# A change to a kernel

A Trainium2 kernel in raw Bass for eight cores. Each change is traced through the code before it is run; then its result is given, and at the end why.

## The inputs

From the reference program:

~~~python
kernel_name = 'mk_metaformer_d1_conv_nhwc512_r4_8652d1'
~~~

The reference program's inputs, by name, type and shape, before any split over the cores:

~~~text
x: float32 [32, 56, 56, 128]
L0_conv_w1: float32 [1, 1, 128, 64]
L0_conv_g1: float32 [64]
L0_conv_b1: float32 [64]
L0_conv_m1: float32 [64]
L0_conv_v1: float32 [64]
L0_conv_w2: float32 [3, 3, 2, 64]
L0_conv_g2: float32 [64]
L0_conv_b2: float32 [64]
L0_conv_m2: float32 [64]
L0_conv_v2: float32 [64]
L0_conv_w3: float32 [1, 1, 64, 128]
L0_conv_g3: float32 [128]
L0_conv_b3: float32 [128]
L0_conv_m3: float32 [128]
L0_conv_v3: float32 [128]
L0_ffn_Wa: float32 [3, 40, 40]
L0_ffn_ba: float32 [3, 40]
L0_ffn_Ws: float32 [3, 40, 40]
L0_ffn_bs: float32 [3, 40]
~~~

## The kernel

This version passes the check below. Parts that the changes do not touch are left out, as marked.

~~~python
from contextlib import ExitStack
import numpy as np
import concourse.bass as bass
from concourse import mybir
F32 = mybir.dt.float32
BF16 = mybir.dt.bfloat16
ALU = mybir.AluOpType
ACT = mybir.ActivationFunctionType
AX_X = mybir.AxisListType.X
P = 128
CORES = 8
BATCH_ALL, HEIGHT, WIDTH, C = 32, 56, 56, 128
BATCH = BATCH_ALL // CORES
CM = 64
HALF = CM // 2
PAIRS = BATCH // 2
NJ, NQ = 7, 8
NPAIR = (NJ + 1) // 2
NK, NO = 4, 2
RING = HEIGHT // (NK * NO)
GROUPS = PAIRS * RING
NT = NJ * P
NH = NT // NO
WPAD = 2
WROW = NJ * NQ * 2
WSLOT = WPAD + WROW
WLEN = RING * NK * WSLOT + 2 * WPAD
WIN_ROWS = (1, 2, 0, 3)
GE = 40
UNITS = 3
U0 = GE + 1
U1 = GE + 2
FW = 32
FB = UNITS * FW
NB = 3
NOUT = 6
H1_COL = (0, 3 * P, 2 * P)
YROWS = 32
YSTEP = 11
NIBBLE = 16
BN_EPS = 0.001
LN1_EPS, LN2_EPS = 1e-6, 1e-5
ROUND = float(2 ** 23)
BIG = float(2 ** 100)
F_NIB, F_HI, F_MID, F_LO, F_ONE, F_OFF = 0, 9, 15, 19, 21, 24
BEHIND = 5
ACT_TILES, ACT_FIRST, FIRST = 3, 2, 5
LAST_FREE = 3
FIRST_TILES = 4
WARM = 8
KEEP_WARM = 5
STEPS = GROUPS + 12
FILLED, FEATURED, DRAINS, LAST_ROWS, LAST_CONV = 6, 9, 14, 17, 19
N_VAR = 1
N_LN = N_VAR + 4
N_RS = 3
N_FEAT = 17
F_READ = 5
N_PICK = 2
N_POST = 8
K_ID, K_W16, K_IOTA, K_EPS, K_NHALF, K_PART = 0, 128, 176, 192, 206, 207
K_END = K_PART + 3
E_BN = K_END
E_W1 = E_BN + 4 * 4
EARLY = E_W1 + CM
# ... lines 66 to 70 left out
LATE = L_L2 + (2 * NB - 1) * YROWS
def build(nc, x, early, late, out):
    ctx = ExitStack()
    with ctx:
        def sb(name, shape, dt=F32):
            return ctx.enter_context(nc.sbuf_tensor(name, shape, dt))
        def sem(name):
            return ctx.enter_context(nc.semaphore(name))
# ... lines 79 to 85 left out
        l0_raw = late_sb[0:FB, L_L0:L_L1]
        l1_sb = late_sb[0:UNITS * U0, L_L1:L_L2].rearrange("p (s n) -> p s n", s=2)
        l2_sb = late_sb[0:UNITS * U1, L_L2:LATE].rearrange("p (b n) -> p b n", n=YROWS)
        warm = sb("warm", [P, 1])
        bn_scale = sb("bn_scale", [P, 4])
# ... lines 91 to 130 left out
        ft_sb = sb("ft_sb", [FB, 2, NB * P], BF16)
        h0_sb = sb("h0_sb", [UNITS * U0, 3, 4 * P])
        h1_sb = sb("h1_sb", [UNITS * U1, 5 * P])
        yt_sb = sb("yt_sb", [NB * YROWS, P])
        both = sb("both", [P, 2, NJ, 3, 2])
        ysel = sb("ysel", [P, 2, NJ, 3])
# ... lines 137 to 141 left out
        pt = ctx.enter_context(nc.psum_tensor("pt", [P, 1024], F32))
        p3 = ctx.enter_context(nc.psum_tensor("p3", [P, 1024], F32))
        p1 = ctx.enter_context(nc.psum_tensor("p1", [P, 512], F32))
        p2 = ctx.enter_context(nc.psum_tensor("p2", [P, 512], F32))
        ph0 = ctx.enter_context(nc.psum_tensor("ph0", [P, 512], F32))
        pm = ctx.enter_context(nc.psum_tensor("pm", [P, 512], F32))
        pyt = p1[0:NB * YROWS, 0:P]
        py = pt[:, NT:NT + NB * YROWS]
        early_loaded = sem("early_loaded")
        late_loaded = sem("late_loaded")
# ... lines 152 to 171 left out
        h2_ready = sem("h2_ready")
        c3_psum = sem("c3_psum")
        x1_steps = sem("x1_steps")
        feat_steps = sem("feat_steps")
        ft_psum = sem("ft_psum")
        ft_ready = sem("ft_ready")
        h0_psum = sem("h0_psum")
        h0_ready = sem("h0_ready")
        h1_psum = sem("h1_psum")
        h1_ready = sem("h1_ready")
        yt_psum = sem("yt_psum")
        yt_ready = sem("yt_ready")
        y_psum = sem("y_psum")
        base_ready = sem("base_ready")
        z_act_ready = sem("z_act_ready")
        pick_steps = sem("pick_steps")
        post_steps = [sem(f"post_steps{n}") for n in range(2)]
        BN3_DIAG = 3
        CONV3_SETUP = BN3_DIAG + 1 + 2 * NO
        N_SETUP = CONV3_SETUP + 9 + UNITS + 2
        N_BN = 5
        N_CLEARED = 7
        BN_SCALE1, BN_SCALE2, BN_SCALE3 = 0, 2, 3
        def at(g, count, stage, *part):
            if 0 <= g < count:
                stage(g, *part)
        def act_tiles(g):
            return ACT_FIRST if 1 <= g < FIRST else ACT_TILES
        def feature_rows(g):
            return (p2 if g >= GROUPS - LAST_FREE else ph0)[0:FB, 0:NB * P // 2].bitcast(BF16)
        def layer0_bank(g, c):
            if c == 2 and g == GROUPS - 1:
                return p3[:, 0:512]
            return p3[:, 512:1024] if c == 1 and g >= GROUPS - LAST_FREE else ph0
        def layer1_rows(c):
            bank, first, n = ((p1, 0, 2 * P), (pm, 2 * P, 2 * P), (pm, P, P))[c]
            return bank[0:UNITS * U1, first:first + n]
        with nc.Block() as block:
            @block.sync
            def _(sp):
                def load(g):
                    pair, v = divmod(g, RING)
                    if g >= RING:
                        sp.wait_ge(x1_steps, 2 * (g - RING + 1))
                    if g == 0:
                        sp.dma_start(x_sb[:, v, 0:FIRST_TILES].rearrange("p j c -> p (j c)"), x[g, :, 0:C * FIRST_TILES]).then_inc(x_begun, 16)
                        sp.dma_start(x_sb[:, v, FIRST_TILES:NJ].rearrange("p j c -> p (j c)"), x[g, :, C * FIRST_TILES:NT]).then_inc(x_loaded[v], 16)
                        return
                    if g == 1:
                        sp.wait_ge(x_begun, 16)
                    elif g < 5:
                        sp.wait_ge(x_loaded[g - 2], 16)
                    if g == 4:
                        sp.dma_start(late_sb[:], late).then_inc(late_loaded, 16)
                    sp.dma_start(x_sb[:, v].rearrange("p j c -> p (j c)"), x[g]).then_inc(x_loaded[v], 16)
                def copy_rows(g):
                    pair, v = divmod(g, RING)
                    sp.wait_ge(win_ready, 2 * g + 2)
                    k = NK * v
                    n = NK - 1 if v == RING - 1 else NK
                    sp.dma_start(win[CM:CM + HALF, :, WSLOT * (k + 1):WSLOT * (k + 1 + n)],
                                 win[HALF:CM, :, WSLOT * k:WSLOT * (k + n)]).then_inc(rows_copied[v], 16)
                    n = 1 if v == 0 else 0
                    sp.dma_start(win[CM + HALF:P, :, WSLOT * (k - 1 + n):WSLOT * (k + NK - 1)],
                                 win[0:HALF, :, WSLOT * (k + n):WSLOT * (k + NK)]).then_inc(rows_copied[v], 16)
                def store(g):
                    pair, v = divmod(g, RING)
                    sp.wait_ge(post_steps[g % 2], N_POST * (g // 2 + 1))
                    sp.dma_start(out[g], o_sb[:, v].rearrange("p j c -> p (j c)")).then_inc(out_stored[v], 16)
                for step in range(STEPS):
                    if step < FILLED:
                        at(step, GROUPS, load)
                        at(step - 4, GROUPS, copy_rows)
                    elif step < DRAINS:
                        at(step - 4, GROUPS, copy_rows)
                        at(step, GROUPS, load)
                        at(step - 11, GROUPS, store)
                    else:
                        at(step - 4, GROUPS, copy_rows)
                        at(step - 11, GROUPS, store)
                for v in range(RING):
                    sp.wait_ge(out_stored[v], 16 * PAIRS)
            @block.tensor
            def _(pe):
                def warm_up(_):
                    for n in range(WARM):
                        nc.tensor.matmul(pm[:].rearrange("p (n c) -> p n c", c=P), ones[:], ones[:, None, :].to_broadcast([P, 4, P]),
                                         start=True, stop=True)
                def keep_warm(_):
                    nc.tensor.matmul(pm[:, 0:2 * P].rearrange("p (n c) -> p n c", c=P), ones[:], ones[:, None, :].to_broadcast([P, 2, P]),
                                     start=True, stop=True)
                pe.wait_ge(rings_cleared, 1)
                warm_up(0)
                pe.wait_ge(early_loaded, 16)
                def spread_conv3(_):
                    pe.wait_ge(setup_steps, BN3_DIAG)
                    nc.tensor.matmul(p3[:, 0:2 * C], ones[:], diag[:], start=True, stop=True).then_inc(bn3_psum, 1)
                def transpose(g):
                    v = g % RING
                    pe.wait_ge(z_ready, g + 1)
                    pe.wait_ge(z_act_ready, g + 1)
                    if g >= 1:
                        pe.wait_ge(zt_ready, g)
                    shown = g - 8
                    if shown >= 0:
                        pe.wait_ge(pick_steps, N_PICK * shown + 1)
                    for j in range(NJ):
                        last = nc.tensor.transpose(pt[:, P * j:P * j + P], z_sb[:, v, j], ident)
                    last.then_inc(zt_psum, 1)
                def conv1(g):
# ... lines 282 to 285 left out
                    if g >= 6:
                        pe.wait_ge(h1_ready, 2 * (g - 6) + 1)
                    shown = min(g - 7, GROUPS - 1)
                    if shown >= 0:
                        pe.wait_ge(yt_ready, shown + 1)
                    for h in range(2):
                        for o in range(NO):
                            b = NO * h + o
                            last = nc.tensor.matmul(p1[32 * b:32 * b + 32, 0:NH].rearrange("p (j a) -> p j a", j=NJ),
                                                    w1_sb[:, HALF * h:HALF * h + HALF], zt_sb[:, v, :, 64 * o:64 * o + 64],
                                                    start=True, stop=True)
                    last.then_inc(c1_psum, 1)
                def conv2(g, dx):
                    pair, v = divmod(g, RING)
                    if dx == 0:
# ... lines 301 to 307 left out
                        if g >= 1:
                            pe.wait_ge(h2_ready, 2 * g)
                    first = WSLOT * NK * v + WPAD + 2 * dx
                    for h in range(2):
                        rows = win[:, h, first:first + NK * WSLOT].rearrange("p (k a) -> p k a", a=WSLOT)[:, :, 0:WROW]
                        for o in range(NO):
                            b = NO * o + h
                            last = nc.tensor.matmul(p2[32 * b:32 * b + 32, 0:NH].rearrange("p (k a) -> p k a", k=NK),
                                                    v2_sb[:, h, dx + 1, HALF * o:HALF * o + HALF], rows,
                                                    start=(dx == 0), stop=(dx == -1))
                    if dx == -1:
                        last.then_inc(c2_psum, 1)
                def conv3(g):
                    v = g % RING
                    pe.wait_ge(h2_ready, 2 * (g + 1))
                    if g == 0:
                        pe.wait_ge(setup_steps, CONV3_SETUP)
                    if g >= 1:
                        pe.wait_ge(x1_steps, 2 * g - 1)
                    for j in range(NJ):
                        for o in range(NO):
                            last = nc.tensor.matmul(p3[CM * o:CM * o + CM, P * j:P * j + P], h2_sb[:, j, o], w3_sb[:, o],
                                                    start=True, stop=True)
                    last.then_inc(c3_psum, 1)
                def features(g):
                    v = g % RING
                    pe.wait_ge(feat_steps, N_FEAT * (g + 1))
                    if g == 0:
                        pe.wait_ge(setup_steps, N_SETUP)
                    if g >= GROUPS - LAST_FREE:
                        pe.wait_ge(h2_ready, 2 * GROUPS)
                        pe.wait_ge(ft_ready, g)
                    elif g >= 1:
                        pe.wait_ge(h0_ready, 3 * g)
                    for b in range(NB):
                        last = nc.tensor.transpose(feature_rows(g)[:, P * b:P * b + P], feat[:, v, FB * b:FB * b + FB], ident_bf[:])
                    last.then_inc(ft_psum, 1)
                def cols(c):
                    return (0, 2 * P) if c < 2 else (2 * P, P)
                def layer0(g, c):
                    v = g % RING
                    if c == 0:
                        pe.wait_ge(ft_ready, g + 1)
                    if c > 0 and g >= GROUPS - LAST_FREE:
                        if c == 1 or g == GROUPS - 1:
                            pe.wait_ge(x1_steps, 2 * GROUPS - 1)
                        else:
                            pe.wait_ge(h0_ready, 3 * g + 1)
                    elif c > 0 or g >= 1:
                        pe.wait_ge(h0_ready, 3 * g + c)
                    lo, n = cols(c)
                    for p in range(2):
                        last = nc.tensor.matmul(layer0_bank(g, c)[0:UNITS * U0, n * p:n * p + n], l0_sb[:, c, p], ft_sb[:, g % 2, lo:lo + n],
                                                start=True, stop=True)
                    last.then_inc(h0_psum, 1)
                def layer1(g, c):
                    if c == 0 and g >= 1:
                        pe.wait_ge(yt_ready, g)
                    if c == 1 and g >= 1:
                        pe.wait_ge(h1_ready, 2 * g)
                    pe.wait_ge(h0_ready, 3 * g + c + 1)
                    lo, n = cols(c)
                    for p in range(2):
                        last = nc.tensor.matmul(layer1_rows(c), l1_sb[:, p], h0_sb[:, c, n * p:n * p + n],
                                                start=(p == 0), stop=(p == 1))
                    last.then_inc(h1_psum, 1)
                def layer2(g):
                    v = g % RING
                    pe.wait_ge(h1_ready, 2 * g + 2)
                    if g >= 1:
                        pe.wait_ge(yt_ready, g)
                    newest = min(g + 6, GROUPS - 1)
                    if newest >= 0:
                        pe.wait_ge(win_ready, 2 * (newest + 1))
                    for c, b in ((0, 0), (0, 1), (2, 2), (1, 0), (1, 1)):
                        w = l2_sb[:, 2 * b + (c if b < 2 else 0)]
                        last = nc.tensor.matmul(pyt[YROWS * b:YROWS * (b + 1)], w, h1_sb[:, H1_COL[c] + P * (b % 2):H1_COL[c] + P * (b % 2) + P],
                                                start=(c != 1), stop=(c != 0), skip_group_check=True)
                    last.then_inc(yt_psum, 1)
                def outputs(g):
                    v = g % RING
                    pe.wait_ge(yt_ready, g + 1)
                    if g >= 1:
                        pe.wait_ge(pick_steps, N_PICK * (g - 1) + 1)
                    t = min(g + 7, GROUPS - 1)
                    if t >= 0:
                        pe.wait_ge(zt_ready, t + 1)
                    nc.tensor.transpose(py, yt_sb[:], ident[0:NB * YROWS, 0:NB * YROWS]).then_inc(y_psum, 1)
                for step in range(STEPS):
                    if step < FILLED:
                        at(step - 2, GROUPS, transpose)
                        at(step - 5, GROUPS, conv2, 0)
                        at(step - 5, GROUPS, conv2, 1)
                        at(step - 3, 1, spread_conv3)
                        at(step - 5, GROUPS, conv2, -1)
                        at(step - 2, KEEP_WARM, keep_warm)
                        at(step - 2, GROUPS, conv1)
                        at(step - 2, KEEP_WARM - 2, keep_warm)
                        at(step - 5, GROUPS, conv3)
                    elif step < LAST_ROWS:
                        at(step - 8, GROUPS, features)
# ... lines 409 to 412 left out
                        at(step - 5, GROUPS, conv2, -1)
                        at(step - 9, GROUPS, layer2)
                        at(step - 2, GROUPS, transpose)
                        at(step - 2, KEEP_WARM, keep_warm)
# ... lines 417 to 419 left out
                        at(step - 8, GROUPS, layer0, 1)
                        at(step - 8, GROUPS, layer1, 0)
                        at(step - 8, GROUPS, layer0, 2)
                        at(step - 8, GROUPS, layer1, 1)
                        if step < LAST_ROWS - 1:
                            at(step - 8, GROUPS, layer1, 2)
                    elif step < LAST_CONV:
                        at(step - 8, GROUPS, features)
                        at(step - 5, GROUPS, conv2, 0)
                        at(step - 5, GROUPS, conv2, 1)
                        at(step - 5, GROUPS, conv2, -1)
                        at(step - 9, GROUPS, layer1, 2)
                        at(step - 8, GROUPS, layer0, 0)
                        at(step - 5, GROUPS, conv3)
                        at(step - 9, GROUPS, layer2)
                        at(step - 8, GROUPS, layer0, 1)
                        at(step - 8, GROUPS, layer1, 0)
                        at(step - 9, GROUPS, outputs)
                        at(step - 8, GROUPS, layer0, 2)
                        at(step - 8, GROUPS, layer1, 1)
                    elif step == LAST_CONV:
                        at(step - 8, GROUPS, features)
                        at(step - 9, GROUPS, layer1, 2)
                        at(step - 8, GROUPS, layer0, 0)
                        at(step - 8, GROUPS, layer0, 1)
                        at(step - 9, GROUPS, layer2)
                        at(step - 8, GROUPS, layer1, 0)
                        at(step - 9, GROUPS, outputs)
                        at(step - 8, GROUPS, layer0, 2)
                        at(step - 7, GROUPS, features)
                        at(step - 8, GROUPS, layer1, 1)
                    elif step == LAST_CONV + 1:
                        at(step - 8, GROUPS, layer0, 0)
                        at(step - 8, GROUPS, layer0, 1)
                        at(step - 9, GROUPS, layer1, 2)
                        at(step - 9, GROUPS, layer2)
                        at(step - 8, GROUPS, layer1, 0)
                        at(step - 8, GROUPS, layer0, 2)
                        at(step - 9, GROUPS, outputs)
                        at(step - 8, GROUPS, layer1, 1)
                    elif step == LAST_CONV + 2:
                        at(step - 8, GROUPS, features)
                        at(step - 9, GROUPS, layer1, 2)
                        at(step - 8, GROUPS, layer0, 0)
                        at(step - 8, GROUPS, layer0, 1)
                        at(step - 8, GROUPS, layer0, 2)
                        at(step - 9, GROUPS, layer2)
                        at(step - 8, GROUPS, layer1, 0)
                        at(step - 9, GROUPS, outputs)
                        at(step - 8, GROUPS, layer1, 1)
                    elif step == LAST_CONV + 3:
                        at(step - 9, GROUPS, layer1, 2)
                        at(step - 9, GROUPS, layer2)
                        at(step - 9, GROUPS, outputs)
            @block.scalar
            def _(act):
                act.dma_start(early_sb[:], early).then_inc(early_loaded, 16)
                act.wait_ge(warm_ready, 1)
                nc.scalar.activation(warm[:], warm[:], ACT.Sqrt)
                def zt_out(g):
                    v = g % RING
                    act.wait_ge(zt_psum, g + 1)
                    if g >= RING:
                        act.wait_ge(c1_psum, g - RING + 1)
                    nc.scalar.copy(zt_sb[:, v].rearrange("p j t -> p (j t)"), pt[:, 0:NT]).then_inc(zt_ready, 1)
                def win_out(g, h):
                    v = g % RING
                    if h == 0:
                        act.wait_ge(c1_psum, g + 1)
                        if g == 0:
                            act.wait_ge(bn_folded, N_BN)
                            act.wait_ge(rings_cleared, N_CLEARED)
                        if g >= RING - 1:
                            act.wait_ge(c2_psum, g - RING + 2)
                    block = slice(CM * h, CM * h + CM)
                    dst = win[0:CM, h, WSLOT * NK * v:WSLOT * NK * (v + 1)].rearrange("p (k a) -> p k a", a=WSLOT)[:, :, WPAD:]
                    nc.scalar.activation(dst, p1[block, 0:NH].rearrange("p (a k) -> p k a", k=NK), ACT.Relu,
                                         scale=bn_scale[block, BN_SCALE1 + h:BN_SCALE1 + h + 1],
                                         bias=bn_bias[block, BN_SCALE1 + h:BN_SCALE1 + h + 1]).then_inc(win_ready, 1)
                def h2_out(g):
                    v = g % RING
                    act.wait_ge(c2_psum, g + 1)
                    if g >= 1:
                        act.wait_ge(c3_psum, g)
                    for o in range(NO):
                        rows = slice(CM * o, CM * o + CM)
                        nc.scalar.activation(h2_sb[rows, :, o].rearrange("p j (a k) -> p j a k", k=NK),
                                             p2[rows, 0:NH].rearrange("p (k j a) -> p j a k", k=NK, j=NJ), ACT.Relu,
                                             scale=bn_scale[rows, BN_SCALE2:BN_SCALE2 + 1],
                                             bias=bn_bias[rows, BN_SCALE2:BN_SCALE2 + 1]).then_inc(h2_ready, 1)
                def normalise_act(g, part):
                    v = g % RING
                    if part == 0:
                        act.wait_ge(rs_steps, N_RS * (g + 1))
                        if g >= RING:
                            act.wait_ge(x1_steps, 2 * (g - RING + 1))
                    for j in range(act_tiles(g) - 1) if part == 0 else range(act_tiles(g) - 1, act_tiles(g)):
                        last = nc.scalar.activation(z_sb[:, v, j], x_sb[:, v, j], ACT.Identity,
                                                    scale=rs_sb[:, v, 0, j:j + 1], bias=rs_sb[:, v, 1, j:j + 1])
                    if part == 1:
                        last.then_inc(z_act_ready, 1)
                def ft_out(g):
                    v = g % RING
                    act.wait_ge(ft_psum, g + 1)
                    if g >= 2:
                        act.wait_ge(h0_psum, 3 * (g - 1))
                    nc.scalar.copy(ft_sb[:, g % 2], feature_rows(g)).then_inc(ft_ready, 1)
                def h0_out(g, c):
                    v = g % RING
                    n = 4 * P if c < 2 else 2 * P
                    act.wait_ge(h0_psum, 3 * g + c + 1)
                    if g >= 1:
                        act.wait_ge(h1_psum, 3 * (g - 1) + c + 1)
                    nc.scalar.activation(h0_sb[:, c, 0:n], layer0_bank(g, c)[0:UNITS * U0, 0:n], ACT.Relu).then_inc(h0_ready, 1)
                def h1_out(g, part):
                    bank, first, lo, n = ((p1, 0, 0, 2 * P), (pm, P, 2 * P, 3 * P))[part]
                    act.wait_ge(h1_psum, 3 * g + (1, 3)[part])
                    if g >= 1:
                        act.wait_ge(yt_psum, g)
                    nc.scalar.activation(h1_sb[:, lo:lo + n], bank[0:UNITS * U1, first:first + n], ACT.Relu).then_inc(h1_ready, 1)
                def yt_out(g):
                    v = g % RING
                    act.wait_ge(yt_psum, g + 1)
                    if g >= 1:
                        act.wait_ge(y_psum, g)
                    nc.scalar.copy(yt_sb[:], pyt).then_inc(yt_ready, 1)
                def roots(n):
                    w = n % RING
                    act.wait_ge(ln_steps, N_LN * n + N_VAR)
                    nc.scalar.activation(std[:], veps[:, w], ACT.Sqrt).then_inc(std_ready, 1)
                for step in range(STEPS):
                    if step < FILLED:
                        at(step - 2, GROUPS, normalise_act, 0)
                        at(step - 2, GROUPS, normalise_act, 1)
                        if step < FILLED - 1:
                            at(step - 1, GROUPS + BEHIND, roots)
                        at(step - 3, GROUPS, win_out, 0)
                        at(step - 3, GROUPS, win_out, 1)
                        at(step - 2, GROUPS, zt_out)
                        if step == FILLED - 1:
                            at(step - 1, GROUPS + BEHIND, roots)
                        at(step - 5, GROUPS, h2_out)
                    elif step < LAST_ROWS:
                        if step == FILLED:
                            at(step - 2, GROUPS, normalise_act, 0)
                        at(step - 8, GROUPS, ft_out)
                        at(step - 3, GROUPS, win_out, 0)
                        at(step - 3, GROUPS, win_out, 1)
                        at(step - 2, GROUPS, normalise_act, 1)
                        at(step - 5, GROUPS, h2_out)
                        at(step - 8, GROUPS, h0_out, 0)
                        at(step - 1, GROUPS + BEHIND, roots)
                        at(step - 2, GROUPS, zt_out)
                        at(step - 9, GROUPS, yt_out)
                        at(step - 8, GROUPS, h0_out, 1)
                        at(step - 8, GROUPS, h1_out, 0)
                        at(step - 8, GROUPS, h0_out, 2)
                        at(step - 1, GROUPS, normalise_act, 0)
                        if step < LAST_ROWS - 1:
                            at(step - 8, GROUPS, h1_out, 1)
                    elif step < LAST_CONV:
                        at(step - 8, GROUPS, ft_out)
                        at(step - 5, GROUPS, h2_out)
                        at(step - 9, GROUPS, h1_out, 1)
                        at(step - 8, GROUPS, h0_out, 0)
                        at(step - 1, GROUPS + BEHIND, roots)
                        at(step - 9, GROUPS, yt_out)
                        at(step - 8, GROUPS, h0_out, 1)
                        at(step - 8, GROUPS, h1_out, 0)
                        at(step - 8, GROUPS, h0_out, 2)
                    elif step == LAST_CONV:
                        at(step - 8, GROUPS, ft_out)
                        at(step - 9, GROUPS, h1_out, 1)
                        at(step - 8, GROUPS, h0_out, 0)
                        at(step - 8, GROUPS, h0_out, 1)
                        at(step - 9, GROUPS, yt_out)
                        at(step - 8, GROUPS, h1_out, 0)
                        at(step - 8, GROUPS, h0_out, 2)
                        at(step - 7, GROUPS, ft_out)
                    elif step == LAST_CONV + 1:
                        at(step - 2, GROUPS + BEHIND, roots)
                        at(step - 8, GROUPS, h0_out, 0)
                        at(step - 9, GROUPS, h1_out, 1)
                        at(step - 8, GROUPS, h0_out, 1)
                        at(step - 9, GROUPS, yt_out)
                        at(step - 8, GROUPS, h1_out, 0)
                        at(step - 8, GROUPS, h0_out, 2)
                    elif step == LAST_CONV + 2:
                        at(step - 8, GROUPS, ft_out)
                        at(step - 9, GROUPS, h1_out, 1)
                        at(step - 8, GROUPS, h0_out, 0)
                        at(step - 8, GROUPS, h0_out, 1)
                        at(step - 9, GROUPS, yt_out)
                        at(step - 8, GROUPS, h0_out, 2)
                        at(step - 8, GROUPS, h1_out, 0)
                    elif step == LAST_CONV + 3:
                        at(step - 9, GROUPS, h1_out, 1)
                        at(step - 9, GROUPS, yt_out)
            @block.gpsimd
            def _(pool):
                nc.gpsimd.memset(ones[:], 1.0).then_inc(rings_cleared, 1)
                pads = win[:, :, WSLOT:-WSLOT - 2 * WPAD].rearrange("p h (k a) -> p h k a", a=WSLOT)[:, :, :, 0:WPAD]
                nc.gpsimd.memset(pads, 0.0).then_inc(rings_cleared, 1)
                nc.gpsimd.memset(win[:, :, 0:WSLOT], 0.0).then_inc(rings_cleared, 1)
                nc.gpsimd.memset(win[:, :, -WSLOT - 2 * WPAD:], 0.0).then_inc(rings_cleared, 1)
                nc.gpsimd.memset(feat[:], 0.0).then_inc(rings_cleared, 1)
                nc.gpsimd.memset(h2_sb[:], 0.0).then_inc(rings_cleared, 1)
                nc.gpsimd.memset(l0_sb[:], 0.0).then_inc(rings_cleared, 1)
                pool.wait_ge(early_loaded, 16)
                gain, shift, mean, var = (bn_sb[:, n] for n in range(4))
                nc.gpsimd.tensor_scalar(bn_tmp[:], var, 1.0, BN_EPS, ALU.mult, ALU.add).then_inc(bn_folded, 1)
                pool.wait_ge(bn_folded, 1)
                nc.gpsimd.tensor_tensor(bn_bias[:], bn_tmp[:], neg_half.to_broadcast([P, 4]), ALU.pow).then_inc(bn_folded, 1)
                pool.wait_ge(bn_folded, 2)
                nc.gpsimd.tensor_tensor(bn_scale[:], bn_bias[:], gain, ALU.mult).then_inc(bn_folded, 1)
                pool.wait_ge(bn_folded, 3)
                nc.gpsimd.tensor_tensor(bn_tmp[:], bn_scale[:], mean, ALU.mult).then_inc(bn_folded, 1)
                pool.wait_ge(bn_folded, 4)
                nc.gpsimd.tensor_tensor(bn_bias[:], shift, bn_tmp[:], ALU.subtract).then_inc(bn_folded, 1)
                def scales(n):
                    w = n % RING
                    pool.wait_ge(ln_steps, N_LN * (n + 1))
                    nc.gpsimd.tensor_scalar(rs_sb[:, w, 3].rearrange("p (n j) -> p n j", n=2), stats[:, w, :, 0:NJ, 1], -1.0, 1.0,
                                            ALU.mult, ALU.mult).then_inc(rs_steps, 1)
                    nc.gpsimd.tensor_scalar(rs_sb[:, w, 2], rs_sb[:, w, 0], 1.0, 1.0, ALU.mult, ALU.add).then_inc(rs_steps, 1)
                    pool.wait_ge(rs_steps, N_RS * n + 1)
                    nc.gpsimd.tensor_tensor(rs_sb[:, w, 1], rs_sb[:, w, 0], rs_sb[:, w, 3], ALU.mult).then_inc(rs_steps, 1)
                def base_pool(g, part):
                    v = g % RING
                    w = (v + BEHIND) % RING
                    if part == 0:
                        pool.wait_ge(rs_steps, N_RS * (g + BEHIND + 1))
                        pool.wait_ge(feat_steps, N_FEAT * g + F_READ)
                    half = NJ // 2
                    for j in range(half) if part == 0 else range(half, NJ):
                        last = nc.gpsimd.tensor_scalar(o_sb[:, v, j], o_sb[:, v, j], rs_sb[:, w, 2, NJ + j:NJ + j + 1],
                                                       rs_sb[:, w, 1, NJ + j:NJ + j + 1], ALU.mult, ALU.add)
                    if part == 1:
                        last.then_inc(base_ready, 1)
                def normalise(g):
                    v = g % RING
                    pool.wait_ge(rs_steps, N_RS * (g + 1))
                    if g >= RING:
                        pool.wait_ge(x1_steps, 2 * (g - RING + 1))
                    pool.nop(nofuse=True)
                    for j in range(act_tiles(g), NJ):
                        last = nc.gpsimd.tensor_scalar(z_sb[:, v, j], x_sb[:, v, j], rs_sb[:, v, 0, j:j + 1],
                                                       rs_sb[:, v, 1, j:j + 1], ALU.mult, ALU.add)
                    last.then_inc(z_ready, 1)
                for step in range(STEPS):
# ... lines 670 to 677 left out
                    elif step == DRAINS:
# ... lines 679 to 681 left out
                        at(step - 7, GROUPS, base_pool, 1)
                    else:
                        at(step, GROUPS + BEHIND, scales)
                        if step < DRAINS + 3:
                            for part in range(2):
                                base_pool(2 * step - 22, part)
                            for part in range(2):
                                base_pool(2 * step - 21, part)
                        else:
                            at(step - 5, GROUPS, base_pool, 0)
                            at(step - 5, GROUPS, base_pool, 1)
            @block.vector
            def _(dve):
# ... lines 695 to 697 left out
                def fold_conv3(_):
                    dve.wait_ge(bn_folded, N_BN)
                    nc.vector.tensor_scalar(diag[:, 0:C], ident, bn_scale[:, BN_SCALE3:BN_SCALE3 + 1], None, ALU.mult).then_inc(setup_steps, 1)
                    nc.vector.tensor_scalar(diag[:, C:2 * C], ident, bn_bias[:, BN_SCALE3:BN_SCALE3 + 1], None, ALU.mult).then_inc(setup_steps, 1)
                def split_conv3(_):
                    k = BN3_DIAG
                    dve.wait_ge(late_loaded, 16)
                    dve.wait_ge(rings_cleared, N_CLEARED)
                    dve.wait_ge(bn3_psum, 1)
                    nc.vector.tensor_tensor(w3_sb[:], w3_raw[:, None, :].to_broadcast([P, NO, C]),
                                            p3[:, None, 0:C].to_broadcast([P, NO, C]), ALU.mult).then_inc(setup_steps, 1)
                    dve.wait_ge(setup_steps, k + 1)
                    for o in range(NO):
                        row = CM * (1 - o)
                        nc.vector.tensor_copy(w3_sb[row:row + 1, o], p3[row:row + 1, C:2 * C]).then_inc(setup_steps, 1)
                        nc.vector.memset(h2_sb[row:row + 1, :, o], 1.0).then_inc(setup_steps, 1)
                def split_layer0(_):
# ... lines 715 to 737 left out
                    to += [(0, l0_sb[0:FW, 2, :, U0 * a:U0 * a + U0], 2 * a, 2) for a in range(2)]
                    for row, dst, first, n in to:
                        rows, cols = slice(row, row + FW), slice(U0 * first, U0 * (first + n))
                        nc.vector.scalar_tensor_tensor(dst, part[rows, 2, cols].rearrange("p (s n) -> p s n", n=U0), pick[2][rows],
                                                       wide[rows, cols].rearrange("p (s n) -> p s n", n=U0),
                                                       ALU.mult, ALU.add).then_inc(setup_steps, 1)
                def pair_of(tiles, i):
                    if 2 * i + 1 < NJ:
                        return tiles[:, 2 * i:2 * i + 2].rearrange("p t c -> p c t")
                    return tiles[:, 2 * i, :, None].to_broadcast([P, C, 2])
                def stats1(g, i):
                    pair, v = divmod(g, RING)
                    if g == 0 and i == 0:
                        dve.wait_ge(x_begun, 16)
                    if i == (FIRST_TILES // 2 if g == 0 else 0):
                        dve.wait_ge(x_loaded[v], 16 * (pair + 1))
                    last = nc.vector.bn_stats(stats[:, v, 0, 2 * i:2 * i + 2].rearrange("p t s -> p (t s)"), pair_of(x_sb[:, v], i))
                    if i == NPAIR - 1:
                        last.then_inc(stats1_taken, 1)
                def stats2(g, i):
                    v = g % RING
                    if i == 0:
                        dve.wait_ge(x1_steps, 2 * (g + 1))
                    last = nc.vector.bn_stats(stats[:, (v + BEHIND) % RING, 1, 2 * i:2 * i + 2].rearrange("p t s -> p (t s)"),
                                              pair_of(o_sb[:, v], i))
                    if i == NPAIR - 1:
                        last.then_inc(stats2_taken, 1)
                def moments(n):
                    w = n % RING
                    if n == 0:
                        dve.wait_ge(early_loaded, 16)
                    dve.wait_ge(stats1_taken, min(n, GROUPS - 1) + 1)
                    if n >= BEHIND:
                        dve.wait_ge(stats2_taken, n - BEHIND + 1)
                    if n >= RING:
                        dve.wait_ge(z_ready, n - RING + 1)
                        dve.wait_ge(z_act_ready, n - RING + 1)
                    nc.vector.scalar_tensor_tensor(veps[:, w].rearrange("p (n j) -> p n j", n=2), stats[:, w, :, 0:NJ, 2], 1.0 / C,
                                                   eps.rearrange("p (n j) -> p n j", n=2), ALU.mult, ALU.add).then_inc(ln_steps, 1)
                def inverse(n, part):
# ... lines 778 to 785 left out
                    elif part == 2:
                        dve.wait_ge(ln_steps, k + 2)
                        nc.vector.tensor_tensor(near_one[:], half_sq[:], veps[:, w], ALU.mult).then_inc(ln_steps, 1)
                    else:
                        dve.wait_ge(ln_steps, k + 3)
                        old = n - RING - BEHIND
# ... lines 792 to 794 left out
                def residual(g, part):
                    pair, v = divmod(g, RING)
                    z = z_sb[:, v].rearrange("p j c -> p (j c)")
                    if part == 0:
                        dve.wait_ge(c3_psum, g + 1)
                        nc.vector.tensor_tensor(z, p3[:, 0:NT], z, ALU.add).then_inc(x1_steps, 1)
                    else:
                        dve.wait_ge(x1_steps, 2 * g + 1)
                        if g >= RING:
                            dve.wait_ge(out_stored[v], 16 * pair)
                        nc.vector.scalar_tensor_tensor(o_sb[:, v].rearrange("p j c -> p (j c)"), z, 0.0, x_sb[:, v].rearrange("p j c -> p (j c)"),
                                                       ALU.max, ALU.add).then_inc(x1_steps, 1)
                def features(g, part):
# ... lines 808 to 812 left out
                    def spread(ap, n):
                        return ap[:, :, :, None].to_broadcast([P, NJ, ap.shape[2], n])
                    def each(ap, n):
                        return ap[:, :, None].to_broadcast([P, NJ, n])
# ... lines 817 to 851 left out
                    elif part == 5:
# ... lines 853 to 857 left out
                        nc.vector.tensor_tensor(m[:, :, 1], notadd[:], flags[:, :, 2], ALU.mult).then_inc(feat_steps, 1)
                    else:
                        dve.wait_ge(feat_steps, k + 13)
                        nc.vector.scalar_tensor_tensor(f[:, :, F_NIB:F_HI].rearrange("p t (a n) -> p t a n", n=3), spread(best[:], 3), float(NIBBLE),
# ... lines 862 to 864 left out
                def post(g, part):
# ... lines 866 to 892 left out
                    elif part in (6, 7):
                        n, lo = ((0, 32), (1, 36))[part - 6]
                        dve.wait_ge(done, k + part - 1)
                        if part == 6:
                            dve.wait_ge(base_ready, g + 1)
                        o = o_sb[:, v, :, lo:lo + NIBBLE]
                        nc.vector.scalar_tensor_tensor(o, hot[:, g % 2, :, n], 2.0, o, ALU.mult, ALU.add).then_inc(done, 1)
                    else:
                        dve.wait_ge(done, k + 7)
                        o = o_sb[:, v, :, 40]
                        nc.vector.scalar_tensor_tensor(o, yclip[:, g % 2, :, 2], 0.5, o, ALU.is_gt, ALU.add).then_inc(done, 1)
                for step in range(STEPS):
# ... lines 905 to 915 left out
                    elif step < FEATURED:
# ... lines 917 to 925 left out
                        at(step - 2, GROUPS, stats1, 1)
                        at(step - 3, GROUPS + BEHIND if step > FILLED else 0, inverse, 1)
                        at(step - 12, GROUPS, post, 7)
                        at(step - 3, GROUPS + BEHIND if step > FILLED else 0, inverse, 2)
                        at(step - 9, GROUPS, features, 3)
                        at(step - 3, GROUPS + BEHIND if step > FILLED else 0, inverse, 3)
                        at(step - 12, GROUPS, post, 8)
                        at(step - 9, GROUPS, features, 4)
# ... lines 934 to 1041 left out
                    elif step == LAST_CONV + 3:
# ... lines 1043 to 1052 left out
                        at(step - 11, GROUPS, post, 8)
                    else:
                        at(step - 11, GROUPS, post, 0)
                        at(step - 11, GROUPS, post, 1)
# ... lines 1057 to 1063 left out
def _constants():
    k = np.zeros((P, K_END), np.float32)
    k[:, K_ID:K_ID + P] = np.eye(P)
    k[:, K_W16:K_W16 + 48] = np.tile(np.arange(-16, 0), 3)
    k[:, K_IOTA:K_IOTA + 16] = np.arange(1, 17)
    k[:, K_EPS:K_EPS + NJ] = LN1_EPS
    k[:, K_EPS + NJ:K_EPS + 2 * NJ] = LN2_EPS
    k[:, K_NHALF] = -0.5
    for row, part in _feature_parts():
        for t in range(UNITS):
            k[FW * t + row, K_PART + part] = 1.0
    return k
def _feature_parts():
    rows = [(F_NIB + 3 * a + n, n) for a in range(3) for n in range(3)]
    rows += [(F_HI + 3 * a + n, n) for a in range(2) for n in range(3)]
    rows += [(F_MID + 2 * a + n, n) for a in range(2) for n in range(2)]
    rows += [(F_LO + a, 0) for a in range(2)]
    rows += [(F_ONE + n, n) for n in range(3)]
    rows += [(F_OFF + a, 0) for a in range(2)]
    return rows
def _layer0(W, b):
    out = np.zeros((2, 2, FW, U0), np.float32)
    for pos in range(2):
        for p in range(2):
            o = out[pos, p]
            nib = (0, 2) if pos == 0 else (1, 0)
            for n in range(3):
                o[F_NIB + 3 * nib[0] + n, :GE] = W[p][0][:, 0]
# ... lines 1092 to 1101 left out
def _place(inputs):
# ... lines 1103 to 1105 left out
    for n, part in enumerate("gbmv"):
        p1, p2, p3 = f[part + "1"], f[part + "2"], f[part + "3"]
        bn[:, n, 0] = np.tile(p1[:HALF], 4)
        bn[:, n, 1] = np.tile(p1[HALF:], 4)
        bn[:, n, 2] = np.tile(p2, 2)
# ... lines 1111 to 1119 left out
    l0 = np.tile(_layer0(W, bias).transpose(2, 0, 1, 3), (UNITS, 1, 1, 1))
    l1 = np.zeros((UNITS, U0, 2, UNITS, U1), np.float32)
    l2 = np.zeros((UNITS, U1, 2 * NB - 1, YROWS), np.float32)
    for p in range(2):
        for t in range(UNITS):
# ... lines 1125 to 1127 left out
        def head(t, m, row, which):
            l2[t, :GE, m, row] = W[p][2][which]
            l2[t, GE + p, m, row] = bias[p][2][which]
        last = GE - 1
        for j in range(NJ):
            b, t = divmod(j, UNITS)
            row = YSTEP * j - YROWS * b + p
            if b < NB - 1:
                head(t, 2 * b, row, 25)
                head(t, 2 * b + 1, row + 2, 25)
                head(t, 2 * b + 1, row + 4, last)
            else:
                head(0, 2 * b, row, 25)
                head(1, 2 * b, row + 2, 25)
                head(1, 2 * b, row + 4, last)
    early = np.zeros((P, EARLY), np.float32)
    late = np.zeros((P, LATE), np.float32)
    for first, part in ((0, _constants()), (E_BN, bn), (E_W1, f["w1"].reshape(C, CM))):
        early[:, first:first + part.size // P] = part.reshape(P, -1)
    w3 = np.tile(f["w3"].reshape(CM, C), (NO, 1))
    for first, rows, part in ((L_V2, P, v2), (L_W3, P, w3), (L_L0, FB, l0), (L_L1, UNITS * U0, l1), (L_L2, UNITS * U1, l2)):
        late[:rows, first:first + part.size // rows] = part.reshape(rows, -1)
    return {"early": early, "late": late}
IMAGE_DIMS = (PAIRS, 2, RING, NK, NO, NJ, NQ, C)
GROUP_ORDER = (0, 2, 4, 6, 1, 3, 5, 7)
def _to_groups(images):
    return np.ascontiguousarray(images.reshape(IMAGE_DIMS).transpose(GROUP_ORDER)).reshape(GROUPS, P, NT)
def _from_groups(groups):
    dims = [IMAGE_DIMS[d] for d in GROUP_ORDER]
    return groups.reshape(dims).transpose(np.argsort(GROUP_ORDER)).reshape(BATCH, HEIGHT, WIDTH, C)
def kernel(**inputs):
    import concourse.bacc as bacc
    from concourse.bass_utils import run_bass_kernel_spmd as run
    nc = bacc.Bacc("TRN2", target_bir_lowering=False, num_devices=CORES)
    weights = {f"{n}_dram": a for n, a in _place({n: a for n, a in inputs.items() if n != "x"}).items()}
    x = np.asarray(inputs["x"]).reshape(CORES, BATCH, HEIGHT, WIDTH, C)
    per_core = [{"x_dram": _to_groups(x[core]), **weights} for core in range(CORES)]
    args = [nc.dram_tensor(n, a.shape, mybir.dt.from_np(a.dtype), kind="ExternalInput").ap() for n, a in per_core[0].items()]
    args.append(nc.dram_tensor("out_dram", (GROUPS, P, NT), F32, kind="ExternalOutput").ap())
    build(nc, *args)
    results = run(nc, per_core, core_ids=list(range(CORES))).results
    return np.concatenate([_from_groups(r["out_dram"]) for r in results], axis=0)
~~~

## The check

Each version is built for the chip and then run in the instruction-level simulator with its race detector on. The run must end, and the outputs must be finite and agree with the reference within bounds. A version can fail by a data race, a semaphore race, a deadlock, NaN or inf, wrong values, a read of memory that it has not written, or a refusal by the build. The simulator fills memory that was never written with NaN and refuses most reads of bytes that still belong to an earlier tile.

## Change 1, to the kernel above

~~~diff
--- before.py
+++ after.py
@@ -203,8 +203,11 @@
             if c == 2 and g == GROUPS - 1:
                 return p3[:, 0:512]
             return p3[:, 512:1024] if c == 1 and g >= GROUPS - LAST_FREE else ph0
-        def layer1_rows(c):
-            bank, first, n = ((p1, 0, 2 * P), (pm, 2 * P, 2 * P), (pm, P, P))[c]
+        def layer1_rows(g, c):
+            if g == GROUPS - 1:
+                bank, first, n = ((p2, 2 * P, 2 * P), (pm, 2 * P, 2 * P), (ph0, 0, P))[c]
+            else:
+                bank, first, n = ((p1, 0, 2 * P), (pm, 2 * P, 2 * P), (pm, P, P))[c]
             return bank[0:UNITS * U1, first:first + n]
         with nc.Block() as block:
             @block.sync
@@ -361,16 +364,29 @@
                                                 start=True, stop=True)
                     last.then_inc(h0_psum, 1)
                 def layer1(g, c):
-                    if c == 0 and g >= 1:
+                    if c == 0 and 1 <= g < GROUPS - 1:
                         pe.wait_ge(yt_ready, g)
-                    if c == 1 and g >= 1:
+                    if c == (2 if g == GROUPS - 1 else 1) and g >= 1:
                         pe.wait_ge(h1_ready, 2 * g)
                     pe.wait_ge(h0_ready, 3 * g + c + 1)
                     lo, n = cols(c)
                     for p in range(2):
-                        last = nc.tensor.matmul(layer1_rows(c), l1_sb[:, p], h0_sb[:, c, n * p:n * p + n],
+                        last = nc.tensor.matmul(layer1_rows(g, c), l1_sb[:, p], h0_sb[:, c, n * p:n * p + n],
                                                 start=(p == 0), stop=(p == 1))
                     last.then_inc(h1_psum, 1)
+                def layer2_last(c):
+                    g = GROUPS - 1
+                    if c == 0:
+                        pe.wait_ge(h1_ready, 2 * g + 2)
+                        pe.wait_ge(yt_ready, g)
+                    else:
+                        pe.wait_ge(h1_ready, 2 * g + 3)
+                    for n, b in ((0, 0), (0, 1), (2, 2)) if c == 0 else ((1, 0), (1, 1)):
+                        w = l2_sb[:, 2 * b + (n if b < 2 else 0)]
+                        last = nc.tensor.matmul(pyt[YROWS * b:YROWS * (b + 1)], w, h1_sb[:, H1_COL[n] + P * (b % 2):H1_COL[n] + P * (b % 2) + P],
+                                                start=(n != 1), stop=(n != 0), skip_group_check=True)
+                    if c == 1:
+                        last.then_inc(yt_psum, 1)
                 def layer2(g):
                     v = g % RING
                     pe.wait_ge(h1_ready, 2 * g + 2)
@@ -466,10 +482,11 @@
                         at(step - 9, GROUPS, layer2)
                         at(step - 8, GROUPS, layer1, 0)
                         at(step - 9, GROUPS, outputs)
+                        at(step - 8, GROUPS, layer1, 2)
                         at(step - 8, GROUPS, layer1, 1)
                     elif step == LAST_CONV + 3:
-                        at(step - 9, GROUPS, layer1, 2)
-                        at(step - 9, GROUPS, layer2)
+                        layer2_last(0)
+                        layer2_last(1)
                         at(step - 9, GROUPS, outputs)
             @block.scalar
             def _(act):
@@ -532,8 +549,12 @@
                         act.wait_ge(h1_psum, 3 * (g - 1) + c + 1)
                     nc.scalar.activation(h0_sb[:, c, 0:n], layer0_bank(g, c)[0:UNITS * U0, 0:n], ACT.Relu).then_inc(h0_ready, 1)
                 def h1_out(g, part):
-                    bank, first, lo, n = ((p1, 0, 0, 2 * P), (pm, P, 2 * P, 3 * P))[part]
-                    act.wait_ge(h1_psum, 3 * g + (1, 3)[part])
+                    if g == GROUPS - 1:
+                        bank, first, lo, n = ((p2, 2 * P, 0, 2 * P), (ph0, 0, 2 * P, P), (pm, 2 * P, 3 * P, 2 * P))[part]
+                        act.wait_ge(h1_psum, 3 * g + part + 1)
+                    else:
+                        bank, first, lo, n = ((p1, 0, 0, 2 * P), (pm, P, 2 * P, 3 * P))[part]
+                        act.wait_ge(h1_psum, 3 * g + (1, 3)[part])
                     if g >= 1:
                         act.wait_ge(yt_psum, g)
                     nc.scalar.activation(h1_sb[:, lo:lo + n], bank[0:UNITS * U1, first:first + n], ACT.Relu).then_inc(h1_ready, 1)
@@ -580,9 +601,9 @@
                     elif step < LAST_CONV:
                         at(step - 8, GROUPS, ft_out)
                         at(step - 5, GROUPS, h2_out)
+                        at(step - 1, GROUPS + BEHIND, roots)
                         at(step - 9, GROUPS, h1_out, 1)
                         at(step - 8, GROUPS, h0_out, 0)
-                        at(step - 1, GROUPS + BEHIND, roots)
                         at(step - 9, GROUPS, yt_out)
                         at(step - 8, GROUPS, h0_out, 1)
                         at(step - 8, GROUPS, h1_out, 0)
@@ -609,11 +630,12 @@
                         at(step - 9, GROUPS, h1_out, 1)
                         at(step - 8, GROUPS, h0_out, 0)
                         at(step - 8, GROUPS, h0_out, 1)
+                        at(step - 8, GROUPS, h0_out, 2)
                         at(step - 9, GROUPS, yt_out)
-                        at(step - 8, GROUPS, h0_out, 2)
                         at(step - 8, GROUPS, h1_out, 0)
+                        at(step - 8, GROUPS, h1_out, 1)
+                        at(step - 8, GROUPS, h1_out, 2)
                     elif step == LAST_CONV + 3:
-                        at(step - 9, GROUPS, h1_out, 1)
                         at(step - 9, GROUPS, yt_out)
             @block.gpsimd
             def _(pool):
~~~

### Trace

1. Diff in order, with GROUPS = 14, RING = 7, STEPS = 26, UNITS*U1 = 126.
 - `layer1_rows(g, c)`: for g = 13, c = 0 goes to p2[256:512], c = 1 to pm[256:512], c = 2 to ph0[0:128].
 - `layer1`: for g = 13 the yt_ready wait at c = 0 goes, and the h1_ready wait moves from c = 1 to c = 2.
 - `layer2_last(c)`: layer2(13) is split into two parts in p1, with one yt_psum increment.
 - PE step 21: layer1(13,2) is issued before layer1(13,1). Step 22: both layer2_last parts, then outputs(13).
 - `h1_out`: three parts for g = 13, reading p2, ph0 and pm.
 - ACT steps 17 and 18: roots moves ahead of h1_out(step-9, 1) and h0_out(step-8, 0).
 - ACT step 21: h0_out(13,2) moves before yt_out(12), and three h1_out(13) parts follow. Step 22 keeps yt_out(13).

2. Counts on h1_psum. Groups 0 to 12 give 39. PE step 21 then issues layer1(13,0), (13,2), (13,1), giving 40, 41, 42. `act.wait_ge(h1_psum, 3 * g + part + 1)` asks for 40, 41, 42 for p2, ph0 and pm, so each part waits for the bank that it reads. The Trainium skill's TensorE page says that matmuls complete in program order, so the increment on the second matmul of a pair covers both. h0_out(13,c) asks for 37, 38, 39, all supplied by group 12.

3. Do the h1_sb columns still agree? H1_COL is (0, 384, 256). Part 0 fills 0:256 from p2[256:512]. Part 1 fills 256:384 from ph0[0:128], which is c = 2. Part 2 fills 384:640 from pm[256:512], which is c = 1. These match the old layout, where pm[128:512] went to 256:640.

4. h1_ready: 26 after group 12, then 27, 28, 29. layer2_last(0) waits for 28 and reads columns 0:256 (n = 0) and 256:384 (n = 2), both written. layer2_last(1) waits for 29 and reads 384:640. The only other printed wait on it reachable late is layer2(12) with 26, met by h1_out(12,1). conv1's printed wait reaches 2*7+1 = 15, so the extra increment disturbs nothing.

5. Is p2 free for layer1(13,0)? Its last earlier users are conv2/h2_out and features(13)/ft_out(13), in p2[0:96, 0:192]. features(13) waits `h2_ready, 2 * GROUPS`. layer0(13,0) waits `ft_ready, g + 1` = 14, earlier on the same PE queue, so ft_out's read has finished. The new write also waits for h0_ready 40. No PE write to p2 follows while h1_out(13,0) reads it. Columns 256:512 stay inside one bank, as the skill's PSUM page requires.

6. ph0 for layer1(13,2): for g = 13 only layer0(13,0) uses ph0, since c = 1 uses p3[512:1024] and c = 2 uses p3[0:512]. Its reader h0_out(13,0) makes h0_ready 40; layer1(13,2) waits for `3 * g + c + 1` = 42. While ACT reads ph0 at 41, PE may be writing layer1(13,1), but in pm, another bank.

7. pm: h1_out(12,1) must finish reading pm[128:512] before layer1(13,1) writes. That call no longer carries the h1_ready wait. Could it run early? layer1(13,2) is in front of it on PE and waits `h1_ready, 2 * g` = 26; layer2(12) before both also waits for 26. So pm is released. For g = 12 the condition still chooses c = 1, as before.

8. p1: the wait dropped from layer1(13,0) guarded p1, which that call no longer writes. layer2_last(0) writes pyt, and waits `yt_ready, g` = 13, so yt_out(12) is finished. The dropped win_ready wait of layer2(13) asked for 28; layer2(12) has already waited for 2*(min(18,13)+1) = 28 on this queue.

9. Accumulation in p1: (0,0), (0,1) and (2,2) use start=True on quadrants 0, 1 and 2. (1,0), (1,1) use start=False on quadrants 0 and 1. Nothing writes p1 between the parts. By the skill's PSUM page first_mm clears only the quadrants written, so the later two add onto the right sums. yt_psum becomes 14 after the last matmul; yt_out(13) waits for 14 and `y_psum, g` = 13.

10. ACT/PE cycle at step 21? ACT: ft_out(13), h1_out(12,1), h0_out(13,0..2), yt_out(12), h1_out(13,0..2). PE: features(13), layer1(12,2), layer0(13,0), (13,1), (13,2), layer2(12), layer1(13,0), outputs(12), layer1(13,2), (13,1). h0_out(13,2) needs h0_psum 42, and layer0(13,2) precedes layer2(12). Its x1_steps 27 wait is already asked by layer0(13,1), so no new dependence on DVE arises. yt_out(12) follows layer2(12), outputs(12) follows yt_out(12), and h1_out(13,0) needs yt_psum 13. The chain moves. Step 22: layer2_last needs 28 and 29 from ACT's step 21 entries, which are queued before yt_out(13). No cycle is found.

11. h0_sb and h1_sb reuse: h0_out(13,2) overwrites slot 2 after h1_psum 39, so layer1(12,2) has read it. h1_out(13,*) overwrites h1_sb after yt_psum 13, so layer2(12) has read it.

12. The roots move is the less obvious place. At step 17 roots(16) waits ln_steps 65 before h1_out(8,1). Could moments(16) on DVE need h1_out(8,1) or h0_out(9,0)? The DVE step order is left out. What those two calls release on PE is layer2(8), layer0(9,1) and layer1(9,0); layer2(8) and layer0(9,1) signal only ACT, while layer1(9,0) also needs yt_ready 9. DVE sees that chain only through outputs(8), which needs yt_out(8), and roots stood before yt_out in the old order too. conv3(12) precedes layer2(8) on PE and depends on h2_out(12), still before roots. So no edge from the moved calls to DVE is added. Step 18, with roots(17) and conv3(13), has the same shape.

13. std overwrite: ln_steps 4n+1 includes all four increments of n-1. The inverse lines that read std are partly left out, but this wait is unchanged by the move.

14. Weighing: every new bank use has a wait behind its former reader, and counts and columns agree. The riskiest access is layer1(13,1) into pm without its own wait; layer1(13,2)'s `pe.wait_ge(h1_ready, 2 * g)` in front of it on the in-order PE queue closes it. The hidden DVE order around the moved roots leaves a small doubt. The version is expected to pass.

Verdict before the run: it passes the check (chance of passing: 91 in 100).

### Result

The version passed the check.

## Why change 1 passed

A near version failed with a data race:

~~~text
PsumBankConflict: PSUM bank conflict (core 0): Activation READ(pm) and the earlier PE WRITE(pm) both use PSUM bank 7, partitions 0-31, and nothing orders them: the earlier instruction is PE instruction #823 and engine Activation is only synchronized with PE instructions through #821.
Prior Instruction I-1371 :  PE Matmult out=[dt.float32@pm_set+256:[[512, 126], [1, 256]]] in=[dt.float32@h0_sb_set+768:[[1536, 123], [1, 256]], dt.float32@late_sb_set+802:[[1088, 123], [1, 126]]] start_tensor_calc=False stop_tensor_calc=True tile_size=(128, 128) tile_position=(0, 0)  update:S[h1_psum]++1
[cut]
~~~

From that version to this one:

~~~diff
--- before.py
+++ after.py
@@ -205,6 +205,8 @@
             return p3[:, 512:1024] if c == 1 and g >= GROUPS - LAST_FREE else ph0
         def layer1_rows(g, c):
-            first_bank = (p2, 2 * P, 2 * P) if g == GROUPS - 1 else (p1, 0, 2 * P)
-            bank, first, n = (first_bank, (pm, 2 * P, 2 * P), (pm, P, P))[c]
+            if g == GROUPS - 1:
+                bank, first, n = ((p2, 2 * P, 2 * P), (pm, 2 * P, 2 * P), (ph0, 0, P))[c]
+            else:
+                bank, first, n = ((p1, 0, 2 * P), (pm, 2 * P, 2 * P), (pm, P, P))[c]
             return bank[0:UNITS * U1, first:first + n]
         with nc.Block() as block:
@@ -549,5 +551,5 @@
                 def h1_out(g, part):
                     if g == GROUPS - 1:
-                        bank, first, lo, n = ((p2, 2 * P, 0, 2 * P), (pm, P, 2 * P, P), (pm, 2 * P, 3 * P, 2 * P))[part]
+                        bank, first, lo, n = ((p2, 2 * P, 0, 2 * P), (ph0, 0, 2 * P, P), (pm, 2 * P, 3 * P, 2 * P))[part]
                         act.wait_ge(h1_psum, 3 * g + part + 1)
                     else:
~~~

The tightest place is the last group's early third of layer 1. `at(step - 8, GROUPS, layer1, 2)` now runs just before `at(step - 8, GROUPS, layer1, 1)`. ACT starts reading the c = 2 result when `act.wait_ge(h1_psum, 3 * g + part + 1)` sees 41, and nothing orders that read against the c = 1 matmuls that make 42.

The code is safe because the two results lie in different banks: `(ph0, 0, P)` for c = 2 and `(pm, 2 * P, 2 * P)` for c = 1. The matching read is `(ph0, 0, 2 * P, P)`. ph0 itself is free, since `layer1` waits for h0_ready 42 and h0_out(13, 0) already gave 40.

The near version kept c = 2 in `pm`, at columns 128:256. The columns were disjoint but the bank was shared. The message names the Activation read of `pm` and PE instruction #823, with ACT synchronized only through #821. The input `h0_sb_set+768` with 256 columns is slot 1, second half, so #823 is the closing matmul of a c = 1 call. The group is 13, as in other groups the read of `pm` waits for all three. The Trainium skill's PSUM page gives the rule: two engines on one bank and quadrant collide even at disjoint columns, so the guard must be by bank.

On a chip. No chip run of this version is shown, and a pass in the simulator leaves that open.

The trace in hindsight. The forecast was right. Step 6 decided it: it saw ACT reading ph0 at count 41 while PE writes pm. Step 7 closed pm's former reader.

False parts:
- Step 4, "The only other printed wait on it reachable late is layer2(12)": layer1(13, 2) also waits for h1_ready 26, as step 7 itself quotes.
- Step 12, "waits ln_steps 65": N_LN is 1 + 4 = 5, so roots(16) waits for 5 * 16 + 1 = 81. Its list of what the two moved-past calls release on PE also leaves out layer1(9, 1), which waits for h1_ready 18 from h1_out(8, 1); that call signals only ACT, through h1_psum.
- Step 13, "ln_steps 4n+1 includes all four increments": it is 5n + 1, with five increments per group.

The conclusions survive these corrections. Steps 12 and 13 rested partly on left-out DVE lines; the run settles that the moved roots cause no deadlock or race in the simulator.

To carry over. When one wait for several matmul results is split into a wait per result, check that the PSUM bank and quadrant read at each count are not ones that the following matmuls write with nothing ordering them after that read; disjoint columns of one bank are not enough.
